# A change to a kernel

A Trainium2 kernel in raw Bass. Each change is traced through the code before it is run; then its result is given, and at the end why.

## The inputs

From the reference program:

~~~python
kernel_name = 'mk_flamingo_gated_d4_seqx_r8_9209a3'
~~~

The reference program's inputs, by name, type and shape:

~~~text
x: float32 [32, 128, 128]
ctx_768: float32 [32, 128, 96]
mask_BxS2_bk0: bool [32, 128]
g_xattn: float32 [4]
g_ffn: float32 [4]
L0_xattn_Wv: float32 [64, 128]
L0_xattn_bv: float32 [64]
L0_xattn_Wt: float32 [64, 96]
L0_xattn_bt: float32 [64]
L0_ffn_phi: float32 [128, 64, 32]
L0_ffn_W: float32 [64, 128, 128]
L0_ffn_b: float32 [64, 128]
L1_xattn_Wq: float32 [128, 128]
L1_xattn_bq: float32 [128]
L1_xattn_Wk: float32 [96, 128]
L1_xattn_bk: float32 [128]
L1_xattn_Wv: float32 [96, 128]
L1_xattn_bv: float32 [128]
L1_xattn_W1: float32 [128, 256]
L1_xattn_b1: float32 [256]
L1_xattn_W2: float32 [256, 128]
L1_xattn_b2: float32 [128]
L1_ffn_classifier_weight: float32 [40, 128]
L1_ffn_e_score_correction_bias: float32 [40]
L1_ffn_gate_up_proj: float32 [40, 128, 128]
L1_ffn_down_proj: float32 [32, 128, 64]
L2_xattn_ln_x_g: float32 [96]
L2_xattn_ln_x_b: float32 [96]
L2_xattn_ln_l_g: float32 [128]
L2_xattn_ln_l_b: float32 [128]
L2_xattn_qn_g: float32 [64]
L2_xattn_kn_g: float32 [64]
L2_xattn_Wq: float32 [128, 128]
L2_xattn_Wkv: float32 [256, 96]
L2_xattn_Wlkv: float32 [256, 128]
L2_xattn_Wo: float32 [128, 128]
L2_xattn_bo: float32 [128]
L2_ffn_gate_w: float32 [8, 128]
L2_ffn_w1: float32 [8, 128, 128]
L2_ffn_b1: float32 [8, 128]
L2_ffn_w2: float32 [8, 128, 128]
L2_ffn_b2: float32 [8, 128]
L3_xattn_w_q: float32 [128, 1024]
L3_xattn_w_kv: float32 [96, 2048]
L3_xattn_w_out: float32 [1024, 128]
L3_xattn_b_out: float32 [128]
L3_ffn_w_router: float32 [128]
L3_ffn_w_block: float32 [128, 128]
~~~

## The kernel

This version passes the check below. Parts that the changes do not touch are left out, as marked.

~~~python
from contextlib import ExitStack
import numpy as np
import concourse.bass as bass
from concourse import mybir
F32 = mybir.dt.float32
ALU = mybir.AluOpType
ACT = mybir.ActivationFunctionType
AX = mybir.AxisListType
B, S, D, C = 32, 128, 128, 96
G = 4
GROUPS = B // G
PAIRS = GROUPS // 2
# ... lines 13 to 40 left out
    def sem(self, ctx, name):
        handle = self.nc.alloc_semaphore(name)
        self.layer_semaphores.append(handle)
        return handle
# ... lines 45 to 64 left out
def settled(eng, sem, value, passed):
    eng.wait_ge(sem, value)
    eng.sem_inc(passed, 1)
class Norm:
    def __init__(self, core, ctx, layer, bank, width=D, slots=2, source=None):
        self.core, self.nc, self.bank, self.width = core, core.nc, bank, width
# ... lines 71 to 78 left out
        sem = lambda name: core.sem(ctx, f"{layer}_{name}")
# ... lines 80 to 93 left out
        core = self.core
# ... lines 95 to 116 left out
    def scalar_copy(self, act, i, s, it):
        act.wait_ge(self.turned, it + 1)
        self.nc.scalar.activation(self.xT[:, s, :], self.bank[0:self.width, :],
                                  ACT.Copy).then_inc(self.xT_ready, 1)
class Bias:
    def __init__(self, core, ctx, layer, row, gate):
        self.core, self.nc, self.row, self.gate = core, core.nc, row, gate
# ... lines 124 to 131 left out
        i, s, it = at
# ... lines 133 to 170 left out
def layer0_cosine(core, ctxT, wvT, bv, wtT, bt, ahead):
    nc, H, EPS = core.nc, 64, 1e-8
    with ExitStack() as ctx:
        sb = lambda name, shape: core.sbuf("c0_" + name, shape, ctx=ctx)
        sem = lambda name: core.sem(ctx, "c0_" + name)
        bank = [core.psum(ctx, f"c0_bank{k}", [128, 512]) for k in range(8)]
# ... lines 177 to 186 left out
        projected, squared, summed, rooted = (sem(n) for n in ("projected", "squared", "summed", "rooted"))
# ... lines 188 to 190 left out
        with nc.Block() as block:
            @block.sync
            def _(sp):
# ... lines 194 to 196 left out
                with sp.Fori(1, PAIRS) as i:
                    for s in range(2):
                        sp.wait_ge(projected, i * 2 + s - 1)
# ... lines 200 to 207 left out
            def _(dve):
                dve.sem_inc(updated, 2)
# ... lines 210 to 238 left out
            def _(act):
                act.wait_ge(weights, 64)
                def square(at):
                    i, s, it = at
                    act.wait_ge(projected, it + 1)
# ... lines 244 to 261 left out
            def _(pe):
                pe.wait_ge(weights, 64)
                def project(at):
# ... lines 265 to 268 left out
                    nc.tensor.matmul(vps[0:H, :], wv[:, :], norm.xT[:, s, :], start=True,
                                     stop=True).then_inc(projected, 1)
# ... lines 271 to 291 left out
def layer2_attention(core, ctxT, wq, bq, wk, bk, wv, bv_rows, w1, b1, w2, b2_row, head_mask, ahead):
# ... lines 293 to 295 left out
    with ExitStack() as ctx:
        sb = lambda name, shape: core.sbuf("a1_" + name, shape, ctx=ctx)
        sem = lambda name: core.sem(ctx, "a1_" + name)
# ... lines 299 to 331 left out
        with nc.Block() as block:
# ... lines 333 to 344 left out
            def _(pool):
                pool.sem_inc(normalised, 2)
# ... lines 347 to 377 left out
            def _(dve):
                dve.sem_inc(shifts, 2)
# ... lines 380 to 441 left out
            def _(act):
                act.sem_inc(copies, 2)
                act.sem_inc(keeps, 1)
# ... lines 445 to 456 left out
                def copy_turned(at, b, q):
# ... lines 458 to 460 left out
                    nc.scalar.activation(turned[:, b % 2, 4 * q:4 * q + 4].rearrange("p h q -> p (h q)"),
                                         turn_banks[q % 2][:, :], ACT.Copy).then_inc(copies, 1)
                def keep(at, b):
# ... lines 464 to 466 left out
                    nc.scalar.activation(kept[:, b % 2].rearrange("p k q -> p (k q)"), out_bank[:, 0:2 * S],
                                         ACT.Copy).then_inc(keeps, 1)
# ... lines 469 to 507 left out
            def _(pe):
                pe.sem_inc(flips, 2 * QUADS)
                pe.sem_inc(weighed, 2)
# ... lines 511 to 524 left out
                def scores(at, b):
                    i, s, it = at
                    if b == 0:
                        pe.wait_ge(q_ready, it + 1)
                        pe.wait_ge(masked, it * SUB + SUB)
                    pe.wait_ge(shifts, (it * G + b) * 2 + 2)
                    for r in range(QUADS):
                        rows = slice(32 * r, 32 * r + 32)
                        last = nc.tensor.matmul(score_bank[:, 512 * r:512 * r + 512], qT[rows, s, b * S:(b + 1) * S],
                                                km[rows, s, :, b, :], start=True, stop=True)
                    last.then_inc(scored, 1)
# ... lines 536 to 543 left out
                def weigh(at, b):
                    i, s, it = at
                    n = it * G + b
                    pe.wait_ge(keeps, n + 1)
                    if b == 0:
                        pe.wait_ge(v_ready, it + 1)
                    pe.wait_ge(copies, n * QUADS + QUADS + 2)
                    values = v[:, s, b].rearrange("p h e -> p (h e)")
                    masked_ones = ones[:, :, :].rearrange("p k e -> p (k e)")
                    for part in range(2):
                        for k in range(SUB):
                            for r in range(QUADS):
                                first = SUB * STEP * r + 32 * k
                                what = masked_ones[:, 32 * k:32 * k + 32] if part else values[:, first:first + 32]
                                last = nc.tensor.matmul(out_bank[32 * r:32 * r + 32, part * S:part * S + S], what,
                                                        turned[:, b % 2, 4 * r + k, :], start=k == 0, stop=k == SUB - 1)
                    last.then_inc(weighed, 1)
# ... lines 561 to 567 left out
                                     stop=True).then_inc(hidden, 1)
                def mix(at):
                    pe.wait_ge(h_ready, at[2] * 2 + 2)
                    for b in range(G):
                        bs = slice(b * S, (b + 1) * S)
                        for f in range(2):
                            last = nc.tensor.matmul(work_bank[:, bs], hT[:, f, bs], w2_s[:, f, :], start=f == 0,
                                                    stop=f == 1)
                    last.then_inc(mixed, 1)
                project_keys(FIRST, turn_banks[0])
                norm.tensor_turn(pe, *FIRST)
                project_queries(FIRST, turn_banks[1])
                project_values(FIRST, out_bank)
                norm.tensor_turn(pe, *SECOND)
                scores(FIRST, 0)
                scores(FIRST, 1)
                for q in range(QUADS):
                    turn(FIRST, 0, q)
                pe.wait_ge(spread, 2)
                def group(at, before, after, after2):
                    for b in range(G):
                        batch = batch_at(at, after, b + 2)
                        if batch:
                            scores(*batch)
                        weigh(at, b)
                        batch = batch_at(at, after, b + 1)
                        if batch:
                            turn(*batch, 0)
                            turn(*batch, 1)
                        if after and b == 0:
                            pe.wait_ge(norm.xT_ready, after[2] + 1)
                            project_keys(after, work_bank)
                        if after and b == 1:
                            pe.wait_ge(q_ready, after[2] + 1)
                            project_values(after, work_bank)
                        if before and b == 2:
                            hide(before, 1)
                        if after2 and b == 3:
                            pe.wait_ge(*((updated, before[2] + 1) if before else (v_ready, after[2] + 1)))
                            norm.tensor_turn(pe, *after2)
                        if batch:
                            turn(*batch, 2)
                            turn(*batch, 3)
                        if after and b == 0:
                            pe.wait_ge(k_ready, after[2] + 1)
                            project_queries(after, work_bank)
                        if before and b == 1:
                            if after:
                                pe.wait_ge(v_ready, after[2] + 1)
                            hide(before, 0)
                        if before and b == 2:
                            mix(before)
                stream(pe, group)
                for f in range(2):
                    hide(LAST, f)
                mix(LAST)
PAIRED = 2 * G
def pair_at(at, after, p):
    return (at, p) if p < PAIRED else (after, p - PAIRED) if after else None
def layer6_attention(core, ctxT, held):
    nc, HEADS, DH = core.nc, 16, 64
    TILES = HEADS * DH // 128
    PROJECTIONS = 3 * TILES
    with ExitStack() as ctx:
        sb = lambda name, shape: core.sbuf("a3_" + name, shape, ctx=ctx)
        sem = lambda name: core.sem(ctx, "a3_" + name)
        score_bank = core.psum(ctx, "a3_score_bank", [128, 1024])
        turn_bank = core.psum(ctx, "a3_turn_bank", [128, 1024])
        project_banks = [core.psum(ctx, f"a3_project_bank{k}", [128, 512]) for k in range(2)]
        out_bank, mix_bank = core.psum(ctx, "a3_out_bank", [128, 512]), core.psum(ctx, "a3_mix_bank", [128, 512])
        norm = Norm(core, ctx, "a3", mix_bank)
        start_banks = [project_banks[0][:, :], project_banks[1][:, :], turn_bank[:, 0:512], turn_bank[:, 512:1024]]
        wq_s, wk_s, wv_s, wo_s, bo_s = held.tiles
        bias = Bias(core, ctx, "a3", bo_s, 3)
        cT = sb("cT", [C, 2, N])
        qT, kT = sb("qT", [128, 2, TILES, N]), sb("kT", [128, 2, TILES, N])
        v = sb("v", [S, 2, G, HEADS * DH])
        negmax, sums, rsums = sb("negmax", [S, 2, 8]), sb("sums", [S, 2, 8]), sb("rsums", [S, 2, 8])
        probs, turned = sb("probs", [S, 2, 8, S]), sb("probsT", [S, 2, 8, S])
        oT = sb("oT", [128, 2, TILES, S])
# ... lines 648 to 654 stand in the diff
        mixed, updated = sem("mixed"), sem("updated")
        ctx_groups = ctxT.rearrange("c (i s n) -> c i s n", s=2, n=N)
        FIRST, SECOND, LAST = (0, 0, 0), (0, 1, 1), (PAIRS - 1, 1, GROUPS - 1)
        TURN_NORM_AT = 5
        def projection_out(s, n):
            if n < 2 * TILES:
                return (qT, kT)[n % 2][:, s, n // 2, :]
            b, half = divmod(n - 2 * TILES, 2)
            return v[:, s, b, half * 512:half * 512 + 512]
        def projections_of(p):
            return range(3 * p, 3 * p + 3)
        with nc.Block() as block:
            @block.sync
            def _(sp):
                for s in range(2):
                    sp.dma_start(cT[:, s, :], ctx_groups[:, 0, s, :]).then_inc(ctx_landed[s], 16)
                sp.wait_ge(start_projected, PROJECTIONS)
                sp.dma_start(cT[:, 0, :], ctx_groups[:, 1, 0, :]).then_inc(ctx_landed[0], 16)
                sp.wait_ge(projected, PROJECTIONS)
                sp.dma_start(cT[:, 1, :], ctx_groups[:, 1, 1, :]).then_inc(ctx_landed[1], 16)
                with sp.Fori(2, PAIRS) as i:
                    for s in range(2):
                        sp.wait_ge(projected, (i * 2 + s - 2) * PROJECTIONS)
                        sp.dma_start(cT[:, s, :], ctx_groups[:, i, s, :]).then_inc(ctx_landed[s], 16)
            @block.gpsimd
            def _(pool):
                pool.sem_inc(normalised, 2)
                for at in (FIRST, SECOND):
                    norm.gpsimd_rstd(pool, *at)
                def normalise(at, p):
                    n, u = at[2] * PAIRED + p, p % 2
                    pool.wait_ge(inverted, n + 1)
                    nc.gpsimd.tensor_tensor(probs[:, u], probs[:, u],
                                            rsums[:, u, :].unsqueeze(2).to_broadcast([S, 8, S]),
                                            ALU.mult).then_inc(normalised, 1)
                bias.gpsimd_start(pool)
                normalise(FIRST, 0)
                normalise(FIRST, 1)
                def group(at, before, after, after2):
                    for p in range(PAIRED):
                        pair = pair_at(at, after, p + 2)
                        if pair:
                            normalise(*pair)
                        if p == 0:
                            bias.gpsimd_add(pool, at, norm.xn_done)
                        if after2 and p == 2:
                            norm.gpsimd_rstd(pool, *after2)
# ... lines 702 to 707 stand in the diff
                norm.vector(dve, *SECOND)
                dve.wait_ge(held.landed, held.all)
                bias.vector_start()
                def empty_start(n):
                    dve.wait_ge(start_projected, n + 1)
                    nc.vector.tensor_copy(projection_out(0, n), start_banks[n % 4]).then_inc(start_by_dve, 1)
                def shift(at, p):
                    n, u = at[2] * PAIRED + p, p % 2
                    scores = score_bank[:, :].rearrange("p (h k) -> p h k", h=8)
                    dve.wait_ge(scored, n + 1)
                    nc.vector.tensor_reduce(negmax[:, u, :], scores, AX.X, ALU.max, negate=True).then_inc(maxed, 1)
                    dve.wait_ge(flips, n + 1)
                    dve.wait_ge(maxed, n + 1)
                    nc.vector.tensor_tensor(probs[:, u], scores, negmax[:, u, :].unsqueeze(2).to_broadcast([S, 8, S]),
                                            ALU.add).then_inc(shifts, 1)
                def total(at, p):
                    n, u = at[2] * PAIRED + p, p % 2
                    dve.wait_ge(exps, n + 1)
                    nc.vector.tensor_reduce(sums[:, u, :], probs[:, u], AX.X, ALU.add).then_inc(summed, 1)
                    dve.wait_ge(normalised, n + 1)
                    dve.wait_ge(summed, n + 1)
                    nc.vector.reciprocal(rsums[:, u, :], sums[:, u, :]).then_inc(inverted, 1)
                def update(at, b):
                    i, s, it = at
                    x = core.X_groups[:, i, s, b, :]
                    bias.vector_wait(dve, at)
# ... lines 734 to 739 stand in the diff
                shift(FIRST, 1)
                total(FIRST, 0)
                shift(FIRST, 2)
                total(FIRST, 1)
                def group(at, before, after, after2):
                    for p in range(PAIRED):
# ... lines 746 to 751 stand in the diff
                        if p == 0 and before:
                            update(before, G - 1)
                        if p and p % 2 == 0:
                            update(at, p // 2 - 1)
                        if after2 and p == 1:
                            norm.vector_stats(dve, *after2)
                        if after2 and p == 3:
                            norm.vector_normalise(dve, *after2)
                stream(dve, group)
# ... lines 761 to 767 stand in the diff
                def empty_start(n):
                    act.wait_ge(start_projected, n + 1)
                    nc.scalar.activation(projection_out(0, n), start_banks[n % 4], ACT.Copy).then_inc(start_by_act, 1)
# ... lines 771 to 777 stand in the diff
                    nc.scalar.activation(probs[:, u], probs[:, u], ACT.Exp, scale=DH ** -0.5).then_inc(exps, 1)
                def copy_turned(at, p):
                    n, u = at[2] * PAIRED + p, p % 2
                    act.wait_ge(weighed, n + 1)
                    act.wait_ge(flips, n + 3)
                    nc.scalar.activation(turned[:, u].rearrange("p h q -> p (h q)"), turn_bank[:, :],
                                         ACT.Copy).then_inc(copies, 1)
                def keep_out(at, p):
                    n, (b, j) = at[2] * PAIRED + p, divmod(p, 2)
                    act.wait_ge(mixed, at[2] * G + b + 1)
                    act.wait_ge(weighed, n + 3)
                    nc.scalar.activation(oT[:, b % 2, 4 * j:4 * j + 4, :],
                                         out_bank[:, :].rearrange("p (t q) -> p t q", t=4), ACT.Copy).then_inc(oT_ready, 1)
                for n in range(0, PROJECTIONS, 2):
                    empty_start(n)
                norm.scalar_copy(act, *SECOND)
                exponentiate(FIRST, 0)
                exponentiate(FIRST, 1)
                copy_turned(FIRST, 0)
                exponentiate(FIRST, 2)
                def group(at, before, after, after2):
                    for p in range(PAIRED):
                        pair = pair_at(at, after, p + 1)
# ... lines 801 to 814 stand in the diff
            @block.tensor
            def _(pe):
                pe.sem_inc(flips, 2)
                pe.sem_inc(weighed, 2)
                pe.sem_inc(mixed, 2)
                pe.wait_ge(held.landed, held.all)
                def project(s, n, ps):
                    if n < 2 * TILES:
                        w, tokens = ((wq_s, norm.xT), (wk_s, cT))[n % 2]
                        return nc.tensor.matmul(ps, w[:, n // 2 * 128:n // 2 * 128 + 128], tokens[:, s, :],
                                                start=True, stop=True)
                    b, half = divmod(n - 2 * TILES, 2)
                    return nc.tensor.matmul(ps, cT[:, s, b * S:(b + 1) * S], wv_s[:, half * 512:half * 512 + 512],
                                            start=True, stop=True)
                def project_ahead(at, n):
                    i, s, it = at
# ... lines 831 to 838 stand in the diff
                    pe.wait_ge(shifts, it * PAIRED + p + 1)
                    for k in range(4):
                        for r in range(2):
                            rows, tokens = slice(64 * r, 64 * r + 64), slice(b * S, (b + 1) * S)
                            last = nc.tensor.matmul(score_bank[:, (4 * r + k) * S:(4 * r + k + 1) * S],
                                                    qT[rows, s, 4 * j + k, tokens], kT[rows, s, 4 * j + k, tokens],
                                                    start=True, stop=True)
                    last.then_inc(scored, 1)
                def turn(at, p):
                    n, u = at[2] * PAIRED + p, p % 2
                    pe.wait_ge(copies, n + 1)
                    pe.wait_ge(normalised, n + 3)
                    for h in range(8):
                        last = nc.tensor.transpose(turn_bank[:, h * S:(h + 1) * S], probs[:, u, h, :], core.ident[:, :])
                    last.then_inc(flips, 1)
                def weigh(at, p):
                    i, s, it = at
                    n, u, (b, j) = it * PAIRED + p, p % 2, divmod(p, 2)
                    pe.wait_ge(copies, n + 2)
                    pe.wait_ge(oT_ready, n + 1)
                    for k in range(4):
                        for r in range(2):
                            h = 8 * j + 2 * k + r
                            last = nc.tensor.matmul(out_bank[64 * r:64 * r + 64, k * S:(k + 1) * S],
                                                    v[:, s, b, h * DH:(h + 1) * DH], turned[:, u, 4 * r + k, :],
                                                    start=True, stop=True)
                    last.then_inc(weighed, 1)
                def mix(at, b):
                    it = at[2]
                    pe.wait_ge(oT_ready, it * PAIRED + 2 * b + 3)
                    pe.wait_ge(updated, it * G + b + 1)
                    for t in range(TILES):
                        last = nc.tensor.matmul(mix_bank[:, 0:D], oT[:, b % 2, t, :], wo_s[:, t, :], start=t == 0,
                                                stop=t == TILES - 1)
                    last.then_inc(mixed, 1)
                norm.tensor_turn(pe, *FIRST)
                pe.wait_ge(ctx_landed[0], 16)
                pe.wait_ge(norm.xT_ready, 1)
                for n in range(PROJECTIONS):
                    if n >= 4:
                        pe.wait_ge((start_by_act, start_by_dve)[n % 2], (n - 4) // 2 + 1)
                    project(0, n, start_banks[n % 4]).then_inc(start_projected, 1)
                norm.tensor_turn(pe, *SECOND)
                pe.wait_ge(start_by_act, PROJECTIONS // 2)
                pe.wait_ge(start_by_dve, PROJECTIONS // 2)
                for p in range(3):
                    scores(FIRST, p)
                turn(FIRST, 0)
                def group(at, before, after, after2):
                    i, s, it = at
                    for p in range(PAIRED):
                        mine = projections_of(p)
                        pair = pair_at(at, after, p + 1)
                        if pair:
# ... lines 893 to 904 stand in the diff
                        if p and p % 2 == 0:
# ... lines 906 to 916 stand in the diff
                stream(pe, group)
                mix(LAST, G - 1)
def layer7_selected_gelu(core, w_router, w_block, out):
    nc, SELECTED = core.nc, S * 3 // 4
    ROUNDS = SELECTED // 8
    with ExitStack() as ctx:
        sb = lambda name, shape: core.sbuf("f3_" + name, shape, ctx=ctx)
        sem = lambda name: core.sem(ctx, "f3_" + name)
        bank = [core.psum(ctx, f"f3_bank{k}", [128, 512]) for k in range(8)]
        norm = Norm(core, ctx, "f3", bank[0])
        wr, wb = sb("wr", [D, 1]), sb("wb", [D, D])
        scores = sb("scores", [S, B])
        scores_v = scores[:, :].rearrange("p (i s j) -> p i s j", s=2, j=G)
        gelu, diff, gn = sb("gelu", [S, 2, G, D]), sb("diff", [S, B, D]), sb("gated_n", [S, 2, G, D])
        diff_v = diff[:, :, :].rearrange("p (i s j) d -> p i s j d", s=2, j=G)
        cand, top8, selected, pick = sb("cand", [B, 2, S]), sb("top8", [B, 8]), sb("selected", [B, S]), sb("pick", [S, B])
        weights, scored, score_kept, gelu_done, diff_done, updated = (
            sem(n) for n in ("weights", "scored", "score_kept", "gelu_done", "diff_done", "updated"))
        turned, chain, selected_done, selected_turned, pick_done = (
            sem(n) for n in ("scores_turned", "ranking", "selected_done", "selected_turned", "pick_done"))
        gated, finished, stored = sem("gated"), sem("finished"), sem("stored")
        out_groups = out.rearrange("(g j) s d -> s g j d", j=G)
        with nc.Block() as block:
            @block.sync
            def _(sp):
                load(sp, weights, [(wr[:, :], w_router), (wb[:, :], w_block)])
                for g in range(GROUPS):
                    sp.wait_ge(finished, g + 1)
                    sp.dma_start(out_groups[:, g], core.X[:, g * G:g * G + G, :]).then_inc(stored, 16)
                sp.wait_ge(stored, 16 * GROUPS)
            @block.gpsimd
            def _(pool):
                pool.sem_inc(diff_done, 2)
                for it in range(2):
                    norm.gpsimd_rstd(pool, 0, it, it)
                def group(at, before, after, after2):
                    i, s, it = at
                    if after2:
                        norm.gpsimd_rstd(pool, *after2)
                    x = core.X_groups[:, i, s]
                    pool.wait_ge(gated, it + 1)
                    nc.gpsimd.tensor_tensor(x, x, gn[:, s], ALU.add).then_inc(updated, 1)
                    pool.wait_ge(gelu_done, it + 1)
                    nc.gpsimd.tensor_tensor(diff_v[:, i, s], gelu[:, s], norm.xn[:, s], ALU.subtract)\
                        .then_inc(diff_done, 1)
                stream(pool, group)
            @block.vector
            def _(dve):
                norm.vector(dve, 0, 0, 0)
                norm.vector(dve, 0, 1, 1)
                def group(at, before, after, after2):
                    i, s, it = at
                    if after2:
                        norm.vector_stats(dve, *after2)
                    dve.wait_ge(scored, it + 1)
                    nc.vector.tensor_copy(scores_v[:, i, s, :], bank[4 + s][:, 0:G]).then_inc(score_kept, 1)
                    if after2:
                        dve.wait_ge(diff_done, it + 3)
                        dve.wait_ge(gated, it + 1)
                        norm.vector_normalise(dve, *after2)
                stream(dve, group)
                dve.wait_ge(turned, 1)
                nc.vector.tensor_copy(cand[:, 0, :], bank[6][0:B, 0:S]).then_inc(chain, 1)
                for r in range(ROUNDS):
                    dve.wait_ge(chain, 2 * r + 1)
                    nc.vector.max(top8[:, :], cand[:, r % 2, :]).then_inc(chain, 1)
                    dve.wait_ge(chain, 2 * r + 2)
                    nc.vector.match_replace(cand[:, 1 - r % 2, :], top8[:, :], cand[:, r % 2, :], -BIG)\
                        .then_inc(chain, 1)
                dve.wait_ge(chain, 2 * ROUNDS + 1)
                nc.vector.tensor_scalar(selected[:, :], cand[:, ROUNDS % 2, :], -BIG, None, ALU.is_equal)\
                    .then_inc(selected_done, 1)
                dve.wait_ge(selected_turned, 1)
                nc.vector.tensor_scalar(pick[:, :], bank[7][:, 0:B], core.gates[:, 7:8], None, ALU.mult)\
                    .then_inc(pick_done, 1)
                dve.wait_ge(pick_done, 1)
                dve.wait_ge(updated, GROUPS)
                dve.wait_ge(diff_done, GROUPS + 2)
                for b in range(B):
                    last = nc.vector.scalar_tensor_tensor(out=core.X[:, b, :], in0=diff[:, b, :], scalar=pick[:, b:b + 1],
# ... lines 997 to 1000 left out
            def _(act):
                norm.scalar_copy(act, 0, 0, 0)
                norm.scalar_copy(act, 0, 1, 1)
                def group(at, before, after, after2):
# ... lines 1005 to 1007 left out
                    nc.scalar.activation(gn[:, s], norm.xn[:, s], ACT.Copy, scale=core.gates[:, 7:8]).then_inc(gated, 1)
# ... lines 1009 to 1015 left out
            def _(pe):
# ... lines 1017 to 1034 left out
                nc.tensor.transpose(bank[6][0:B, 0:S], scores[:, :], core.ident[:, :]).then_inc(turned, 1)
                pe.wait_ge(selected_done, 1)
                nc.tensor.transpose(bank[7][:, 0:B], selected[:, :], core.ident[0:B, 0:B]).then_inc(selected_turned, 1)
def layer5_experts(core, gate_wT, w1T, b1, w2T, b2, ahead):
# ... lines 1039 to 1041 left out
    with ExitStack() as ctx:
        sb = lambda name, shape: core.sbuf("f2_" + name, shape, ctx=ctx)
        sem = lambda name: core.sem(ctx, "f2_" + name)
        bank = [core.psum(ctx, f"f2_bank{k}", [128, 512]) for k in range(8)]
# ... lines 1046 to 1067 left out
        with nc.Block() as block:
# ... lines 1069 to 1078 left out
            def _(act):
                norm.scalar_copy(act, 0, 0, 0)
                norm.scalar_copy(act, 0, 1, 1)
                def group(at, before, after, after2):
                    i, s, it = at
                    act.wait_ge(norm.xT_ready, it + 1)
                    nc.scalar.activation(xT_groups[:, i, s, :], norm.xT[:, s, :], ACT.Copy).then_inc(all_turned, 1)
# ... lines 1086 to 1090 left out
                for g in range(GROUPS):
                    act.wait_ge(wT_turned, g + 1)
                    nc.scalar.activation(wT[:, g * N:(g + 1) * N], bank[2 + g % 2][0:E, :], ACT.Copy).then_inc(wT_kept, 1)
# ... lines 1094 to 1184 left out
        with nc.Block() as block:
            @block.tensor
            def _(pe):
                pe.sem_inc(mixed, 2)
# ... lines 1189 to 1207 left out
            def _(act):
                act.sem_inc(activated, 2)
# ... lines 1210 to 1217 left out
            def _(dve):
                dve.sem_inc(added, 2)
# ... lines 1220 to 1231 left out
def layer3_experts(core, held, ahead):
    nc, ER, EZ, TOP, I, SCALE = core.nc, 32, 8, 6, 64, 2.5
# ... lines 1234 to 1238 left out
    with ExitStack() as ctx:
        sb = lambda name, shape: core.sbuf("f1_" + name, shape, ctx=ctx)
        sem = lambda name: core.sem(ctx, "f1_" + name)
# ... lines 1242 to 1263 left out
        with nc.Block() as block:
            @block.sync
            def _(sp):
                sp.sem_inc(weighted, 2)
# ... lines 1268 to 1297 left out
            def _(dve):
                dve.sem_inc(gateds, 2)
                dve.sem_inc(updated, 2)
# ... lines 1301 to 1362 left out
            def _(act):
# ... lines 1364 to 1366 left out
                def keep_routing(s, it):
                    act.wait_ge(w_turned, it + 1)
                    nc.scalar.activation(wT[:, s, :], turn_bank[0:ER, :], ACT.Copy).then_inc(wT_ready, 1)
# ... lines 1370 to 1386 left out
            def _(pe):
                pe.sem_inc(downs, KEPT)
# ... lines 1389 to 1428 left out
def layer4_perceiver(core, ctx_nat, lnx_g, lnx_b, lnl_g, lnl_b, q_gamma, k_gamma, held):
# ... lines 1430 to 1432 left out
    with ExitStack() as ctx:
        sb = lambda name, shape, dt=F32: core.sbuf("a2_" + name, shape, dt, ctx=ctx)
        sem = lambda name: core.sem(ctx, "a2_" + name)
        bank = [core.psum(ctx, f"a2_bank{k}", [128, 512]) for k in range(8)]
# ... lines 1437 to 1452 left out
        sc, negmax = sb("scores", [S, 2, H, G, 2 * S]), sb("negmax", [S, H, G])
# ... lines 1454 to 1473 left out
        with nc.Block() as block:
# ... lines 1475 to 1508 left out
            def _(dve):
                dve.sem_inc(updated, 1)
# ... lines 1511 to 1594 left out
            def _(act):
# ... lines 1596 to 1604 left out
                def keep_projections(at):
                    i, s, it = at
                    for b in range(G):
                        act.wait_ge(lat_proj, it * G + b + 1)
                        nc.scalar.activation(qk[:, s, b, 0:2, :].rearrange("p c d -> p (c d)"), lat_bank(b)[:, 0:2 * D],
                                             ACT.Copy)
                        nc.scalar.activation(v[:, s, b, 1, :], lat_bank(b)[:, 2 * D:3 * D], ACT.Copy).then_inc(lat_kept, 1)
                        act.wait_ge(ctx_proj, it * G + b + 1)
                        nc.scalar.activation(qk[:, s, b, 2, :], ctx_bank(b)[:, 0:D], ACT.Copy)
                        nc.scalar.activation(v[:, s, b, 0, :], ctx_bank(b)[:, D:2 * D], ACT.Copy).then_inc(ctx_kept, 1)
# ... lines 1615 to 1620 left out
                def copy_queries_keys(at):
                    i, s, it = at
                    for c, (out, gain) in enumerate(((qT[:, s], q_gain[:, 0:1]), (kT[:, s, :, 1, :], vecs[:, 5:6]),
                                                      (kT[:, s, :, 0, :], vecs[:, 5:6]))):
                        act.wait_ge(qk_turned, it * 3 + c + 1)
                        nc.scalar.activation(out, bank[c % 2][:, :].rearrange("p (b k) -> p b k", b=G), ACT.Copy,
# ... lines 1627 to 1632 left out
                def group(at, before, after, after2):
# ... lines 1634 to 1644 left out
                    for n in (2, 3):
                        act.wait_ge(flips, it * 4 + n + 1)
                        nc.scalar.activation(pT[:, s, n].rearrange("p a k -> p (a k)"), bank[6 + n % 2][:, :], ACT.Copy)\
                            .then_inc(pT_act, 1)
                    act.wait_ge(o_turned, it + 1)
                    nc.scalar.activation(oT[:, s, :], bank[3][:, :], ACT.Copy).then_inc(oT_ready, 1)
# ... lines 1651 to 1654 left out
            def _(pe):
# ... lines 1656 to 1687 left out
                def group(at, before, after, after2):
# ... lines 1689 to 1702 left out
                    def weigh(b):
                        if b < 2:
                            pe.wait_ge(pT_dve, it * 2 + b + 1)
                        else:
                            pe.wait_ge(pT_act, it * 2 + b - 1)
                        for h in range(H):
                            for half in range(2):
                                last = nc.tensor.matmul(bank[2][:, (b * H + h) * DH:(b * H + h + 1) * DH],
                                                        pT[:, s, b, 2 * h + half, :], v[:, s, b, half, h * DH:(h + 1) * DH],
                                                        start=half == 0, stop=half == 1)
                        return last
                    for n in range(4):
                        if n >= 2:
                            weigh(n - 2)
# ... lines 1717 to 1722 left out
                    weigh(2)
                    last = weigh(3)
# ... lines 1725 to 1737 left out
def layer1_soft_moe(core, held, w, bias):
# ... lines 1739 to 1749 left out
    with ExitStack() as ctx:
        sb = lambda name, shape: core.sbuf("f0_" + name, shape, ctx=ctx)
        sem = lambda name: core.sem(ctx, "f0_" + name)
        bank = lambda name: core.psum(ctx, f"f0_{name}_bank", [128, 512])
# ... lines 1754 to 1806 left out
        with nc.Block() as block:
# ... lines 1808 to 1964 left out
            def _(act):
                for g in range(GROUPS):
                    act.wait_ge(turned, g + 1)
                    nc.scalar.activation(xT[:, group(g), :].rearrange("d b t -> d (b t)"), expert_banks[g % 2][:, :],
                                         ACT.Copy).then_inc(xT_ready, 1)
                def step(due, chunk_due, t, i):
                    at = due(COPY)
                    if at:
# ... lines 1973 to 1976 left out
                        nc.scalar.activation(raw[:, m % RING].rearrange("p b n -> p (b n)"), logit_banks[m % 2][:, :],
                                             ACT.Copy).then_inc(raws, 1)
                    at = due(DISPATCH)
                    if at:
# ... lines 1981 to 1984 left out
                        nc.scalar.activation(slots[:, m % KEPT].rearrange("d b n -> d (b n)"), slot_bank[:, :],
                                             ACT.Copy).then_inc(slots_kept, 1)
                    at = due(KEEP_TURNED)
                    if at:
# ... lines 1989 to 1992 left out
                        nc.scalar.activation(backT[:, m % TURNED].rearrange("n b t -> n (b t)"), turn_bank[:, :],
                                             ACT.Copy).then_inc(backT_kept, 1)
# ... lines 1995 to 2133 left out
        core = Core(nc, ctx)
# ... lines 2135 to 2177 left out
~~~

## The check

Each version is built for the chip and then run in the instruction-level simulator with its race detector on. The run must end, and the outputs must be finite and agree with the reference within bounds. A version can fail by a data race, a semaphore race, a deadlock, NaN or inf, wrong values, a read of memory that it has not written, or a refusal by the build. The simulator fills memory that was never written with NaN and refuses most reads of bytes that still belong to an earlier tile. The race detector takes semaphore waits and drains, with what follows from them, as order. Queue order serves between TensorE's matmuls and transposes, except in the row-tile case below; on another engine it does not order a compute instruction's write after an earlier compute instruction's read, whatever the distance. It also counts as data races, when nothing orders them, two engines on one PSUM bank and 32-partition quadrant, reads included; two matmuls from different row tiles of one tiling mode into one bank and quadrant; and two Pool instructions in which different Q7 cores both read or both write the same 16 partitions, the cores being counted from each operand's start partition. A wait on an engine's compute instruction covers its earlier compute instructions. Most reads of SBUF or PSUM bytes last written under another tensor's name are refused, padding included.

## Change 1, to the kernel above

~~~diff
--- before.py
+++ after.py
@@ -648,7 +648,7 @@
         ctx_landed = [sem("ctx_landed0"), sem("ctx_landed1")]
         start_projected, start_by_act, start_by_dve = (
             sem(n) for n in ("start_projected", "start_emptied_by_scalar", "start_emptied_by_vector"))
-        projected, emptied = sem("projected"), sem("emptied")
+        projected, emptied_act, emptied_dve = sem("projected"), sem("emptied_by_scalar"), sem("emptied_by_vector")
         scored, maxed, shifts, exps = sem("scored"), sem("maxed"), sem("shifts"), sem("exps")
         summed, inverted, normalised = sem("summed"), sem("inverted"), sem("normalised")
         flips, copies, weighed, oT_ready = sem("flips"), sem("copies"), sem("weighed"), sem("oT_ready")
@@ -702,6 +702,7 @@
                 stream(pool, group)
             @block.vector
             def _(dve):
+                dve.sem_inc(emptied_dve, PAIRED)
                 dve.sem_inc(shifts, 1)
                 dve.sem_inc(updated, 1)
                 norm.vector(dve, *FIRST)
@@ -734,6 +735,10 @@
                     dve.wait_ge(mixed, it * G + b + 3)
                     nc.vector.scalar_tensor_tensor(out=x, in0=mix_bank[:, 0:D], scalar=core.gates[:, 3:4],
                                                    in1=x, op0=ALU.mult, op1=ALU.add).then_inc(updated, 1)
+                def empty(at, n):
+                    i, s, it = at
+                    dve.wait_ge(projected, (it - 1) * PROJECTIONS + n + 1)
+                    nc.vector.tensor_copy(projection_out(s, n), project_banks[n % 2][:, :]).then_inc(emptied_dve, 1)
                 for n in range(1, PROJECTIONS, 2):
                     empty_start(n)
                 shift(FIRST, 0)
@@ -746,6 +751,8 @@
                         pair = pair_at(at, after, p + 2)
                         if pair:
                             total(*pair)
+                        if after:
+                            empty(after, projections_of(p)[0])
                         pair = pair_at(at, after, p + 3)
                         if pair:
                             shift(*pair)
@@ -761,7 +768,7 @@
                 update(LAST, G - 1)
             @block.scalar
             def _(act):
-                act.sem_inc(emptied, 2)
+                act.sem_inc(emptied_act, 2 * PAIRED)
                 act.sem_inc(copies, 1)
                 act.sem_inc(oT_ready, 1)
                 norm.scalar_copy(act, *FIRST)
@@ -771,7 +778,8 @@
                 def empty(at, n):
                     i, s, it = at
                     act.wait_ge(projected, (it - 1) * PROJECTIONS + n + 1)
-                    nc.scalar.activation(projection_out(s, n), project_banks[n % 2][:, :], ACT.Copy).then_inc(emptied, 1)
+                    nc.scalar.activation(projection_out(s, n), project_banks[n % 2][:, :],
+                                         ACT.Copy).then_inc(emptied_act, 1)
                 def exponentiate(at, p):
                     n, u = at[2] * PAIRED + p, p % 2
                     act.wait_ge(shifts, n + 2)
@@ -801,14 +809,12 @@
                         if pair:
                             copy_turned(*pair)
                         if after:
-                            for n in projections_of(p)[0:2]:
+                            for n in projections_of(p)[1:]:
                                 empty(after, n)
                         pair = pair_at(at, after, p + 3)
                         if pair:
                             exponentiate(*pair)
                         keep_out(at, p)
-                        if after:
-                            empty(after, projections_of(p)[2])
                         if after2 and p == TURN_NORM_AT:
                             norm.scalar_copy(act, *after2)
                 stream(act, group)
@@ -831,8 +837,14 @@
                     if n == 0:
                         pe.wait_ge(ctx_landed[s], i * 16 + 16)
                         pe.wait_ge(norm.xT_ready, it + 1)
-                    pe.wait_ge(emptied, (it - 1) * PROJECTIONS + n + 1)
+                    if n >= 2:
+                        wait_emptied(it, n - 1)
+                    else:
+                        wait_emptied(it - 1, PROJECTIONS + n - 1)
                     project(s, n, project_banks[n % 2][:, :]).then_inc(projected, 1)
+                def wait_emptied(it, n):
+                    pe.wait_ge(emptied_dve, it * PAIRED + (n + 2) // 3)
+                    pe.wait_ge(emptied_act, it * 2 * PAIRED + n - (n + 2) // 3)
                 def scores(at, p):
                     i, s, it = at
                     b, j = divmod(p, 2)
@@ -893,12 +905,6 @@
                             turn(*pair)
                         if after:
                             project_ahead(after, mine[0])
-                        if after and p in (5, 6):
-                            pe.wait_ge(emptied, it * PROJECTIONS + (8, 16)[p - 5] + 2)
-                        pair = pair_at(at, after, p + 3)
-                        if pair:
-                            scores(*pair)
-                        if after:
                             project_ahead(after, mine[1])
                         if p == 0 and before:
                             mix(before, G - 1)
@@ -906,11 +912,16 @@
                             if after2 and p == TURN_NORM_AT + 1:
                                 pe.wait_ge(norm.xT_ready, after2[2] + 1)
                             mix(at, p // 2 - 1)
-                        if p == 0:
-                            pe.wait_ge(emptied, it * PROJECTIONS + 2)
-                        weigh(at, p)
                         if after:
                             project_ahead(after, mine[2])
+                        if after and p in (5, 6):
+                            wait_emptied(it + 1, (8, 16)[p - 5])
+                        pair = pair_at(at, after, p + 3)
+                        if pair:
+                            scores(*pair)
+                        if p == 0:
+                            wait_emptied(it, PROJECTIONS)
+                        weigh(at, p)
                         if after2 and p == TURN_NORM_AT:
                             pe.wait_ge(updated, it * G + 3)
                             norm.tensor_turn(pe, *after2)
~~~

### Trace

1. The hunks, in order.
   - Semaphores: `emptied` becomes `emptied_act` and `emptied_dve`.
   - Vector: an initial `dve.sem_inc(emptied_dve, PAIRED)`; a new `empty` using `tensor_copy` from `project_banks[n % 2]`; a call on projection 3p between `total` and `shift`.
   - Scalar: initial increment of 16 in place of 2; `empty` signals `emptied_act`; it takes 3p+1 and 3p+2, both before `exponentiate` and `keep_out`.
   - Tensor: new `wait_emptied`; `project_ahead` uses it; in `group`, `scores(p+3)` moves behind the mixes and the third projection; the two readiness waits are re-expressed.

2. Constants. TILES is 8, PROJECTIONS 24, PAIRED 8. `projections_of(p)` gives 3p, 3p+1, 3p+2. Vector empties 8 per group (0, 3, ..., 21) and Scalar 16. Initial 8 and 16 stand for group 0, which the start banks emptied. Among the first n projections Vector's share is ceil(n/3) = `(n + 2) // 3`. For n=8 that is 3 (0, 3, 6), leaving 5 (1, 2, 4, 5, 7). For n=16 it is 6 and 10. For n=24 it is 8 and 16. The formula agrees with the split.

3. Does `project_ahead` wait for the right bank? Projection n reuses the bank of n-2, so n-1 projections must be out: `wait_emptied(it, n - 1)`. For n=2 this asks for 1 Vector and 0 Scalar beyond the base, which is projection 0. For n=3 it asks for 1 and 1, projections 0 and 1. For n=23 it asks for 22: 8 and 14; Scalar's fourteenth is 20, and Vector's eighth is 21. For n=0, `wait_emptied(it - 1, 23)` asks 8 and 15; 22 is Scalar's fifteenth. For n=1 it asks 8 and 16. In group 1 these read 8, 15 and 8, 16 against the initial 8 and 16, and the real start drains were awaited by `pe.wait_ge(start_by_act, PROJECTIONS // 2)` and its Vector twin.

4. Can Vector and Scalar collide on one projection bank? Projections 3p and 3p+2 share a bank. Scalar reads 3p+2 after `projected` reaches its count; that matmul waited for Vector's drain of 3p. Projections 3p+1 and 3p+3 share the other; the matmul of 3p+3 waits for n=3p+2, giving Vector p+1 and Scalar 2p+1, and Scalar's entry 2p+1 is projection 3p+1. Each pair of accesses to a bank goes through a semaphore chain, so no PSUM collision is open.

5. Is the Vector drain legal? VectorE reads fp32 PSUM and writes fp32 SBUF, as the Trainium skill's PSUM page permits. `projection_out` is [128, 512] in qT, kT and v alike, equal to the bank view.

6. Are qT, kT or v overwritten while read? Writes for `after` go to the other slot s, whose readers are scores and weigh of group it-1. All of those are issued on TensorE before group it's first projection, and the drain waits on `projected`. The Trainium skill states that matmuls complete in program order, so the count covers them. At group 2, projection 0 goes from Scalar (start) to Vector; `start_by_act`, then `projected`, order the two writes.

7. Are the operands ready for moved scores? At p=5 the pair is `after`'s 0, heads of j=0, tiles 0-3, projections 0..7: `wait_emptied(it + 1, 8)`. At p=6, j=1 needs 8..15: count 16. By then TensorE has issued 18 and 21 projections, so the waits can be met. At p=7, pair 2 is covered by the earlier 16. v is complete before the next group's first weigh through `wait_emptied(it, PROJECTIONS)`, which still precedes `weigh(at, 0)`; for it=0 it asks 8 and 16, met initially.

8. Can the new order deadlock? Take group 0, p=0. TensorE: `turn(1)` wants copies 2 (pair 0, Scalar prologue) and normalised 4 (pair 1, Pool prologue). Projection 0 follows, then 1. Projection 2 wants Vector's drain of 0. Vector first does `total(2)`, needing exps 3 from the Scalar prologue and normalised 3, pair 0; both come earlier. It drains 0. Projection 2 goes, then `scores(3)`. Vector's `shift(3)` waits on that score and on flips 4, which is `turn(1)`. Scalar's `copy_turned(1)` precedes its two drains, needing flips of pair 1 and weighed 2, met initially. Then `exponentiate(3)` follows the shift, and `keep_out(0)` follows `weigh(0)`. `weigh(0)` wants copies 2 and oT_ready 1, both met.

9. A middle trip, p=2 of group 1. Mixes stand before the third projection. `mix(at, 0)` wants pairs 0 and 1 kept, Scalar's trips 0 and 1, and the update of `before`'s b=3, Vector's trip 0. Neither needs trip 2's later TensorE work. At p=0, `mix(before, 3)` wants pair 7 kept, in the previous group's Scalar trip 7, and update b=2 from Vector's trip 6. Vector's `update(before, 3)` sits after `shift(3)`; that shift needs scores, which need the third projection, which needs Vector's earlier drain only. At p=6 the `xT_ready` wait needs Scalar's trip 5 end, after TensorE's trip-5 `tensor_turn`. That turn wants two updates of `at`, the second in Vector trip 4. No cycle appears.

10. Last group: `after` is None, so drains, projections and the p=5/6 waits vanish; only the p=0 wait remains, for group 7: 64 and 128, equal to 8+7·8 and 16+7·16.

11. Did the removed order protect something else? Scalar's third drain once sat after `keep_out`. oT is guarded by `oT_ready` and `mixed`, out_bank by `oT_ready`, turn_bank by `copies`, score_bank by `shifts`. negmax's rewrite waits on `scored`, whose matmuls waited on the previous shift; Vector's sums rewrite waits on exps, which follows a shift issued after the earlier reciprocal. None leaned on `emptied`. mix_bank after the SECOND turn is protected by `xT_ready` 2 in `project_ahead` n=0, still before the first mix.

12. Semaphore races: each new semaphore has one incrementing engine, and the initial increment heads its stream. The allocation code is partly left out; one extra semaphore is small growth.

13. Weighing: no fault was found. The riskiest new access is Vector's drain of 3p beside Scalar's of 3p+2 on one bank, closed by `wait_emptied(it, n - 1)` ahead of the matmul and `projected` behind it. The forecast is a pass.

Verdict before the run: it passes the check (chance of passing: 89 in 100).

### Result

The version passed the check.

## Why change 1 passed

A near version failed with a data race:

~~~text
PsumBankConflict: PSUM bank conflict (core 0): PE WRITE(a3_project_bank0) and the earlier Activation READ(a3_project_bank0) both use PSUM bank 4, partitions 0-31, and nothing orders them: the earlier instruction is Activation instruction #1930 and engine PE is only synchronized with Activation instructions through #1929.
Prior Instruction I-16827 : ACT Activation wait:S[a3_projected]>=23 out=[dt.float32@a3_v_set+7168:[[8192, 128], [1, 512]]] in=[dt.float32@a3_project_bank0_set:[[512, 128], [1, 512]], 0, 1, 0] func=ActivationFunctionType.Copy  update:S[a3_emptied_by_scalar]++1
[cut]
~~~

From that version to this one:

~~~diff
--- before.py
+++ after.py
@@ -840,4 +840,6 @@
                     if n >= 2:
                         wait_emptied(it, n - 1)
+                    else:
+                        wait_emptied(it - 1, PROJECTIONS + n - 1)
                     project(s, n, project_banks[n % 2][:, :]).then_inc(projected, 1)
                 def wait_emptied(it, n):
~~~

The riskiest place is the group boundary: each bank's first projection must not overwrite the previous group's last projection in that bank before it is drained. 22 and 0 share `project_banks[0]`, 23 and 1 the other. Inside a group `wait_emptied(it, n - 1)` covers reuse; for n=0 and n=1, from group 2 on, only `wait_emptied(it - 1, PROJECTIONS + n - 1)` does.

The near version lacks that `else`. Its message pairs a PE write of `a3_project_bank0` with a Scalar read that waits for `a3_projected` >= 23. By `(it - 1) * PROJECTIONS + n + 1` that read drains projection 22 of group 1, so the write is likely projection 0 of group 2; the message as printed, cut at its end, shows no PE instruction id. PE was synchronized through #1929, one short of #1930.

With the line, it=2 and n=0 wait for `emptied_dve` 16 and `emptied_act` 31. The latter is the initial 16 plus fifteen drains, and the fifteenth is projection 22. n=1 asks 32, which adds 23.

The rule, in the check, the message and the Trainium skill's PSUM page, is that two engines' accesses to one bank and quadrant need ordering. `wait_emptied(it, PROJECTIONS)` guards `weigh` and comes after these projections, so it cannot replace the line.

On a chip. No chip run of this version is shown, and a pass in the simulator leaves that open.

The trace in hindsight. Step 3 decided it: it worked n=0 and n=1 separately and found 8, 15 and 8, 16 for group 1, with 22 as Scalar's fifteenth drain. That is the place where the near version broke. Step 13 named the in-group pair 3p and 3p+2 as riskiest; the near run shows the group boundary open instead, with step 3 already closing it. The pass settles step 8's and step 9's question of a cycle after the moved `scores`. Step 12 leaned on partly left-out allocation code, and the build accepted the extra semaphore.

To carry over. When draining of two alternating PSUM banks is split between engines with separate counters, check the first write to each bank in a new group against the previous group's last drain of that bank, counting each engine's share.
